# Last-row schedule of a fused adaLN attention and FFN block: attention tile 1 moved to the transpose banks, and the last-row work on all four compute engines reordered

A Trainium2 kernel in raw Bass, reviewed for correctness before it was run.

## The reference

~~~python
import numpy as np
import jax
import jax.numpy as jnp
def _softmax(x, axis=-1):
    return jax.nn.softmax(x, axis=axis)
def _gelu(x):
    return jax.nn.gelu(x, approximate=True)
def _silu(x):
    return jax.nn.silu(x)
def _sigmoid(x):
    return jax.nn.sigmoid(x)
def _layernorm(x, axis=-1, eps=1e-05):
    m = jnp.mean(x, axis=axis, keepdims=True)
    v = jnp.var(x, axis=axis, keepdims=True)
    return (x - m) / jnp.sqrt(v + eps)
def _scatter_add(tgt, idx, src, axis=0):
    return tgt.at[idx].add(src)
def _segment_sum(src, seg, n):
    return jax.ops.segment_sum(src, seg, n)
kernel_name = 'mk_adaln_d1_jaxref_r4_0bc225'
def setup_inputs(seed: int=0):
    np.random.seed(seed)
    _w = jnp.asarray
    def _L0_attn_setup():
        import jax, jax.numpy as jnp
        import numpy as np
        D_MODEL = 256
        N_HEAD = 8
        D_X = 64
        EPS = 1e-06
        key = jax.random.key(seed)
        ks = jax.random.split(key, 7)
        B, L = (4, 2048)
        x = jax.random.normal(ks[0], (B, L, D_MODEL), dtype=jnp.float32)
        s_qkv = 1.0 / np.sqrt(D_MODEL)
        w_qkv = jax.random.uniform(ks[1], (D_MODEL, 3 * N_HEAD * D_X), dtype=jnp.float32, minval=-s_qkv, maxval=s_qkv)
        b_qkv = jax.random.uniform(ks[2], (3 * N_HEAD * D_X,), dtype=jnp.float32, minval=-s_qkv, maxval=s_qkv)
        s_fc = 1.0 / np.sqrt(N_HEAD * D_X)
        w_fc = jax.random.uniform(ks[3], (N_HEAD * D_X, D_MODEL), dtype=jnp.float32, minval=-s_fc, maxval=s_fc)
        b_fc = jax.random.uniform(ks[4], (D_MODEL,), dtype=jnp.float32, minval=-s_fc, maxval=s_fc)
        gamma = jnp.ones((D_MODEL,), dtype=jnp.float32)
        beta = jnp.zeros((D_MODEL,), dtype=jnp.float32)
        return {'x': x, 'w_qkv': w_qkv, 'b_qkv': b_qkv, 'w_fc': w_fc, 'b_fc': b_fc, 'gamma': gamma, 'beta': beta}
    _L0_attn_in = _L0_attn_setup()
    def _L0_ffn_setup():
        import jax, jax.numpy as jnp
        import numpy as np
        DIM = 256
        def _reference_tuple_inner(x, W_r, W_k, W_v, mu_r, mu_k):
            B, T, C = x.shape
            x_prev = jnp.concatenate([jnp.zeros((B, 1, C), x.dtype), x[:, :-1, :]], axis=1)
            xr = mu_r * x + (1.0 - mu_r) * x_prev
            xk = mu_k * x + (1.0 - mu_k) * x_prev
            r = jax.nn.sigmoid(jnp.einsum('btc,dc->btd', xr, W_r))
            k = jnp.einsum('btc,dc->btd', xk, W_k)
            k_act = jnp.square(jax.nn.relu(k))
            out = r * jnp.einsum('btc,dc->btd', k_act, W_v)
            new_state = x[:, -1, :]
            return (out, new_state)
        key = jax.random.key(seed)
        ks = jax.random.split(key, 6)
        B, T, C = (8, 512, DIM)
        x = jax.random.normal(ks[0], (B, T, C), dtype=jnp.float32)
        s = 1.0 / np.sqrt(C)
        W_r = jax.random.uniform(ks[1], (C, C), jnp.float32, -s, s)
        W_k = jax.random.uniform(ks[2], (C, C), jnp.float32, -s, s)
        W_v = jax.random.uniform(ks[3], (C, C), jnp.float32, -s, s)
        mu_r = jax.random.uniform(ks[4], (C,), jnp.float32)
        mu_k = jax.random.uniform(ks[5], (C,), jnp.float32)
        return {'x': x, 'W_r': W_r, 'W_k': W_k, 'W_v': W_v, 'mu_r': mu_r, 'mu_k': mu_k}
    _L0_ffn_in = _L0_ffn_setup()
    _L0_c = _w((lambda *s: np.random.randn(*s).astype(np.float32) * 0.05)(8, 256))
    _L0_wmod = _w((lambda *s: np.random.randn(*s).astype(np.float32) * 0.05)(256, 6 * 256) * 256 ** (-0.5))
    _d = {'L0_attn_x': _L0_attn_in['x'], 'L0_attn_w_qkv': _L0_attn_in['w_qkv'], 'L0_attn_b_qkv': _L0_attn_in['b_qkv'], 'L0_attn_w_fc': _L0_attn_in['w_fc'], 'L0_attn_b_fc': _L0_attn_in['b_fc'], 'L0_attn_gamma': _L0_attn_in['gamma'], 'L0_attn_beta': _L0_attn_in['beta'], 'L0_ffn_W_r': _L0_ffn_in['W_r'], 'L0_ffn_W_k': _L0_ffn_in['W_k'], 'L0_ffn_W_v': _L0_ffn_in['W_v'], 'L0_ffn_mu_r': _L0_ffn_in['mu_r'], 'L0_ffn_mu_k': _L0_ffn_in['mu_k'], 'L0_c': _L0_c, 'L0_wmod': _L0_wmod}
    _x0 = _d['L0_attn_x']
    _d['L0_attn_x'] = jax.random.normal(jax.random.fold_in(jax.random.key(seed), 1), (8, 2048, 256), dtype=_x0.dtype)
    del _x0
    return _d
def reference(L0_attn_x, L0_attn_w_qkv, L0_attn_b_qkv, L0_attn_w_fc, L0_attn_b_fc, L0_attn_gamma, L0_attn_beta, L0_ffn_W_r, L0_ffn_W_k, L0_ffn_W_v, L0_ffn_mu_r, L0_ffn_mu_k, L0_c, L0_wmod):
    def _L0_attn_ref(x, w_qkv, b_qkv, w_fc, b_fc, gamma, beta):
        import jax, jax.numpy as jnp
        import numpy as np
        D_MODEL = 256
        N_HEAD = 8
        D_X = 64
        EPS = 1e-06
        B, L, D = x.shape
        H, dx = (N_HEAD, D_X)
        qkv = x @ w_qkv + b_qkv
        q, k, v = jnp.split(qkv, 3, axis=-1)
        q = q.reshape(B, L, H, dx).transpose(0, 2, 1, 3)
        k = k.reshape(B, L, H, dx).transpose(0, 2, 1, 3)
        v = v.reshape(B, L, H, dx).transpose(0, 2, 1, 3)
        scores = jnp.einsum('bhld,bhle->bhde', q, k) / jnp.sqrt(jnp.asarray(dx, x.dtype))
        attn = jax.nn.softmax(scores, axis=-1)
        out = jnp.einsum('bhld,bhde->bhle', v, attn)
        out = out.transpose(0, 2, 1, 3).reshape(B, L, H * dx)
        out = out @ w_fc + b_fc
        out = out + x
        mu = jnp.mean(out, axis=-1, keepdims=True)
        var = jnp.mean(jnp.square(out - mu), axis=-1, keepdims=True)
        out = (out - mu) * jax.lax.rsqrt(var + EPS) * gamma + beta
        return out
    def _L0_ffn_ref(x, W_r, W_k, W_v, mu_r, mu_k):
        import jax, jax.numpy as jnp
        import numpy as np
        DIM = 256
        def _reference_tuple_inner(x, W_r, W_k, W_v, mu_r, mu_k):
            B, T, C = x.shape
            x_prev = jnp.concatenate([jnp.zeros((B, 1, C), x.dtype), x[:, :-1, :]], axis=1)
            xr = mu_r * x + (1.0 - mu_r) * x_prev
            xk = mu_k * x + (1.0 - mu_k) * x_prev
            r = jax.nn.sigmoid(jnp.einsum('btc,dc->btd', xr, W_r))
            k = jnp.einsum('btc,dc->btd', xk, W_k)
            k_act = jnp.square(jax.nn.relu(k))
            out = r * jnp.einsum('btc,dc->btd', k_act, W_v)
            new_state = x[:, -1, :]
            return (out, new_state)
        return _reference_tuple_inner(x, W_r, W_k, W_v, mu_r, mu_k)[0]
    x = L0_attn_x
    mod = (_silu(L0_c) @ L0_wmod).reshape(L0_c.shape[0], 6, 1, -1)
    sa, ca, ga, sb, cb, gb = (mod[:, 0], mod[:, 1], mod[:, 2], mod[:, 3], mod[:, 4], mod[:, 5])
    ga = (2 * (ga >= 0) - 1) * jnp.maximum(jnp.abs(ga), 0.25)
    gb = (2 * (gb >= 0) - 1) * jnp.maximum(jnp.abs(gb), 0.25)
    h = _layernorm(x, axis=-1) * (1 + ca) + sa
    x = x + ga * _L0_attn_ref(h, L0_attn_w_qkv, L0_attn_b_qkv, L0_attn_w_fc, L0_attn_b_fc, L0_attn_gamma, L0_attn_beta)
    h = _layernorm(x, axis=-1) * (1 + cb) + sb
    x = x + gb * _L0_ffn_ref(h, L0_ffn_W_r, L0_ffn_W_k, L0_ffn_W_v, L0_ffn_mu_r, L0_ffn_mu_k)
    return x
_drawn_inputs = setup_inputs
def setup_inputs(seed=0):
    import zlib
    import numpy as np
    out = dict(_drawn_inputs(seed))
    spreads = {'L0_attn_gamma': (1.0, 0.2), 'L0_attn_beta': (0.0, 0.362)}
    factors = {'L0_attn_b_qkv': 5.515,
     'L0_attn_b_fc': 8.0,
     'L0_ffn_W_r': 8.0,
     'L0_ffn_W_k': 3.093,
     'L0_ffn_W_v': 2.83,
     'L0_ffn_mu_r': 8.0,
     'L0_ffn_mu_k': 5.086}
    for name, (base, spread) in spreads.items():
        noise = np.random.default_rng([zlib.crc32(name.encode()), seed]).standard_normal(out[name].shape)
        drawn = base * np.exp(spread * noise) if base else spread * noise
        out[name] = jnp.asarray(drawn.astype(out[name].dtype))
    for name, factor in factors.items():
        out[name] = (out[name] * factor).astype(out[name].dtype)
    return out
~~~

## The kernel before

This version passed the check below.

Parts that the change does not touch are left out, as marked.

~~~python
from contextlib import ExitStack
import concourse.bass as bass
from concourse import mybir
F32 = mybir.dt.float32
F32R = mybir.dt.float32r
ALU = mybir.AluOpType
ACT = mybir.ActivationFunctionType
AX = mybir.AxisListType.X
P = 128
def adaln_block(nc, x, w_qkv, b_qkv, w_fc, b_fc, gamma, beta, w_r, w_k, w_v, mu_r, mu_k, c, wmod, out):
    B, L, D = x.shape
    HD = w_fc.shape[0]
    DX = 64
    H = HD // DX
    KD = D // P
    NP = H // 2
    CT = 512
    CH = L // CT
    NT = CT // P
    LAST = D - 1
    QK = 2 * HD
    SM_SCALE = float(DX) ** -0.5
    EPS_LN, EPS_ATT = 1e-5, 1e-6
    assert (KD, NP, NT, CH) == (2, 4, 4, 4)
    x_v = x.rearrange("b (j t p) d -> b j p t d", p=P, t=NT)
    out_v = out.rearrange("b (j t p) d -> b j p t d", p=P, t=NT)
    with ExitStack() as ctx:
        def sb(name, shape):
            return ctx.enter_context(nc.sbuf_tensor(name, shape, F32))
        def part(name, shape):
            return ctx.enter_context(nc.sbuf_tensor(name, shape, F32R))
        def bank(name):
            return ctx.enter_context(nc.psum_tensor(name, [P, 512], F32))
        def sem(name):
            return ctx.enter_context(nc.semaphore(name))
        gram = bank("gram")
        tr = [bank(f"tr{h}") for h in range(KD)]
        att = [bank(f"att{q}") for q in range(2)]
        work = [bank(f"work{w}") for w in range(3)]
        def r_banks(alone):
            return (att[0], att[1]) if alone else (work[2], work[0])
        def k_banks(alone):
            return (gram, work[2]) if alone else (work[1], work[2])
        ident = sb("ident", [P, P])
        ident_c = sb("ident_c", [P, KD, D])
        last_c = sb("last_c", [P, D])
        neg_half, half, quarter, minus_one, eps_att = (
            sb(n, [P, NT]) for n in ("neg_half", "half", "quarter", "minus_one", "eps_att"))
        wqkv_sb = sb("wqkv_sb", [P, KD, 3 * HD])
        wqk_last = sb("wqk_last", [P, QK])
        bv_col = sb("bv_col", [P, NP])
        wfc_c = sb("wfc_c", [P, NP, D])
        w_rk_hi = part("w_rk_hi", [P, 2, KD, D])
        w_rk_lo = part("w_rk_lo", [P, 2, KD, D])
        w_v_t = sb("w_v_t", [P, KD, D])
        mu_col = sb("mu_col", [P, 2, KD])
        wv_t = sb("wv_t", [P, NP, D])
        th_c = sb("th_c", [P, KD * B])
        silu_u = sb("silu_u", [P, KD * B])
        silu = sb("silu", [P, KD * B])
        mod_col = sb("mod_col", [P, 8, B])
        vb_col = sb("vb_col", [P, NP, B])
        col8 = sb("col8", [B, 2])
        fc_mean = sb("fc_mean", [P, NP])
        scratch = nc.dram_tensor("row_scratch", [B, 5 * D + QK], F32)
# ... lines 66 to 82 left out
        attn = sb("attn", [P, NP, P])
        m_sb = sb("m_sb", [P, KD, D])
        x_in = sb("x_in", [P, CH, NT, D])
        xb = sb("xb", [P, CH, NT, D])
        z = sb("z", [P, 2, NT, D])
        z_t = sb("z_t", [P, CH, KD, CT])
        st_a = sb("st_a", [P, CH, NT, 6])
        ag_a = sb("ag_a", [P, CH, 8, NT])
# ... lines 91 to 114 left out
        NR = 5 * D + QK
        CB, CA, QB, GB = 0, D, 2 * D, 2 * D + QK
# ... lines 117 to 220 left out
        def _(sp):
# ... lines 222 to 246 left out
            def next_gb(b):
                sp.wait_ge(now_ready, b)
                load_gb(b)
            def store_y(b, j, alone=False):
                sp.wait_ge(y_ready, CH * b + j + 1)
                sp.dma_start(out_v[b, j], y_buf(j, alone)).then_inc(y_stored[j % 2], 16)
# ... lines 253 to 301 left out
        def _(pool):
# ... lines 303 to 338 left out
            def rstd_2(b, j):
# ... lines 340 to 343 left out
                nc.gpsimd.tensor_tensor(ag[:, 1], ag[:, 0], ag[:, 7], ALU.mult).then_inc(rs_2_ready, 1)
            def rstd_o(b, j):
                i, s = CH * b + j, j % 2
                pool.wait_ge(ssq_ready, i + 1)
                nc.gpsimd.tensor_tensor(ve_o[:, s], ssq[:, s], eps_att[:], ALU.add).then_inc(ve_o_done, 1)
                pool.wait_ge(ve_o_done, i + 1)
                nc.gpsimd.tensor_tensor(rs_o[:, s], ve_o[:, s], neg_half[:], ALU.pow).then_inc(rs_o_ready, 1)
            def make_xb(b, j, first=False):
                pool.wait_ge(x_loaded[j], 16 * (b + 1))
                pool.wait_ge(gates_loaded, 16 * (b + 1))
# ... lines 354 to 357 left out
            def prep_wv(b):
# ... lines 359 to 366 left out
                nc.gpsimd.tensor_copy(wv_aug[:, :, LAST], vb_col[:, :, b]).then_inc(wv_ready, 1)
            def low_xk(b, j, alone=False):
                i = CH * b + j
                pool.wait_ge(xk_hi_ready, i + 1)
                nc.gpsimd.tensor_tensor(xk_lo[:], mixed(j, alone)[1], xk_hi[:].bitcast(F32), ALU.subtract).then_inc(xk_lo_ready, 1)
            def add_y(b, j, alone=False):
                i, y_j = CH * b + j, y_buf(j, alone)
                pool.wait_ge(ro_ready, 2 * i + 2)
                nc.gpsimd.tensor_tensor(y_j, y_j, x2[:, j], ALU.add).then_inc(y_ready, 1)
            def row_steps(b, first, far):
                n = b + 1
                rstd_o(b, 0)
                if not first:
                    low_xk(b - 1, 3)
                    add_y(b - 1, 2)
                rstd_2(b, 0)
                if first:
                    rstd_o(b, 1)
                    rstd_a(n, 2)
                    rstd_2(b, 1)
                    low_xk(b, 0)
                    rstd_o(b, 2)
                    rstd_a(n, 3)
                    make_xb(n, 0)
                else:
                    prep_wv(n)
                    rstd_o(b, 1)
                    make_xb(n, 0)
                    rstd_2(b, 1)
                    make_xb(n, 1)
                    low_xk(b, 0)
                    rstd_o(b, 2)
                    add_y(b - 1, 3)
                rstd_2(b, 2)
                if first:
                    make_xb(n, 1)
                make_xb(n, 2)
                rstd_o(b, 3)
                low_xk(b, 1)
                if first:
                    prep_wv(n)
                rstd_2(b, 3)
                make_xb(n, 3)
                add_y(b, 0)
                if far:
                    rstd_a(n + 1, 0)
                low_xk(b, 2)
                if far:
                    rstd_a(n + 1, 1)
                add_y(b, 1)
                if far:
                    rstd_a(n + 1, 2)
                    rstd_a(n + 1, 3)
            def last_row(b):
                rstd_o(b, 0)
                low_xk(b - 1, 3)
                add_y(b - 1, 2)
                rstd_2(b, 0)
                rstd_o(b, 1)
                rstd_o(b, 2)
                rstd_2(b, 1)
                add_y(b - 1, 3)
                rstd_o(b, 3)
                low_xk(b, 0)
                rstd_2(b, 2)
                low_xk(b, 1)
                rstd_2(b, 3)
                low_xk(b, 2, alone=True)
                add_y(b, 0)
                low_xk(b, 3, alone=True)
                for j in range(1, CH):
                    add_y(b, j, alone=True)
            build_constants()
            for j in range(CH):
                rstd_a(0, j)
            pool.wait_ge(w_copied, 2)
            pool.wait_ge(vb_ready, 1)
            prep_wv(0)
            for j in range(CH):
                make_xb(0, j, first=True)
            rstd_a(1, 0)
            rstd_a(1, 1)
            row_steps(0, True, True)
            with pool.Fori(1, B - 2) as b:
                row_steps(b, False, True)
            row_steps(B - 2, False, False)
            last_row(B - 1)
        @block.scalar
        def _(act):
# ... lines 456 to 475 left out
            def copy_z_t(b, j):
                i = CH * b + j
                for h in range(KD):
                    act.wait_ge(z_turned, 2 * i + h + 1)
                    nc.scalar.activation(z_t[:, j, h], tr[h][:], ACT.Copy).then_inc(z_t_ready, 1)
            def copy_gram(b):
                act.wait_ge(z_used, CH * (b + 1))
                nc.scalar.activation(g_sb[:, 0], gram[:, 0:D], ACT.Copy)
                nc.scalar.activation(g_sb[:, 1, P:D], gram[:, D:D + P], ACT.Copy).then_inc(g_up_ready, 1)
            def copy_gram_low(b):
                act.wait_ge(gram_turned, b + 1)
                nc.scalar.activation(g_sb[:, 1, 0:P], gram[:, D + P:2 * D], ACT.Copy).then_inc(g_ready, 1)
            def copy_gq(b):
                for m in range(KD):
                    act.wait_ge(gq_done, 2 * b + m + 1)
                    nc.scalar.activation(gq[:, m], att[m][:], ACT.Copy).then_inc(gq_ready, 1)
            def exps(b):
                act.wait_ge(s_dif_ready, b + 1)
                nc.scalar.activation(s_exp[:], s_dif[:], ACT.Exp, scale=SM_SCALE).then_inc(exp_done, 1)
            def copy_pv(b):
                for g in range(2):
                    act.wait_ge(pv_done, 2 * b + g + 1)
                    nc.scalar.activation(pv_t[:, 2 * g:2 * g + 2].rearrange("p n d -> p (n d)"), att[g][:],
                                         ACT.Copy).then_inc(pv_ready, 1)
            def squares(b, j):
                i, s = CH * b + j, j % 2
                if j == CH - 1:
                    wait_past(act, y_ready, CH * b)
                for t in range(NT):
                    if t % 2 == 0:
                        act.wait_ge(att_done, 2 * i + t // 2 + 1)
                    sq = nc.scalar.activation(x2[:, j, t], att[t // 2][:, (t % 2) * D:(t % 2 + 1) * D], ACT.Square,
                                              scale=float(D) ** -0.5, accum_out=ssq[:, s, t:t + 1])
                sq.then_inc(ssq_ready, 1)
            def copy_h2(b, j):
                i = CH * b + j
                for h in range(KD):
                    act.wait_ge(z2_turned, 2 * i + h + 1)
                    nc.scalar.activation(h2t[:, h, 1 + j * CT:1 + (j + 1) * CT], tr[h][:], ACT.Identity,
                                         bias=mod_now[:, h:h + 1], scale=mod_now[:, 2 + h:3 + h]).then_inc(h2_ready, 1)
            def split_xr(b, j, alone=False):
                i = CH * b + j
                wait_past(act, r_done, 2 * i)
                act.wait_ge(xr_mixed, i + 1)
                nc.scalar.activation(xr_hi[:], mixed(j, alone)[0], ACT.Copy).then_inc(xr_hi_ready, 1)
            def split_xk(b, j, alone=False):
                i = CH * b + j
                wait_past(act, k_done, 2 * i)
                act.wait_ge(xk_mixed, i + 1)
                nc.scalar.activation(xk_hi[:], mixed(j, alone)[1], ACT.Copy).then_inc(xk_hi_ready, 1)
            def take_r(b, j, alone=False):
                i, y_j = CH * b + j, y_buf(j, alone)
                if not alone:
                    wait_past(act, y_stored[j % 2], 16 * (2 * b + j // 2))
                for q in range(2):
                    act.wait_ge(r_done, 2 * i + q + 1)
                    nc.scalar.activation(y_j[:, 2 * q:2 * q + 2].rearrange("p t d -> p (t d)"), r_banks(alone)[q][:],
                                         ACT.Tanh, scale=0.5).then_inc(th_ready, 1)
            def take_k(b, j, alone=False, halves=(0, 1)):
                i = CH * b + j
                for h in halves:
# ... lines 537 to 539 left out
                    act.wait_ge(k_pos_ready, 2 * i + h + 1)
                    nc.scalar.activation(k[:], k[:], ACT.Square).then_inc(k_sq_ready, 1)
                    act.wait_ge(k_sq_ready, 2 * i + h + 1)
                    nc.scalar.activation(k_hi[:, h], k[:], ACT.Copy).then_inc(k_hi_ready, 1)
            def prep_base_qk(b):
                act.wait_ge(prep_step, 2 * b + 2)
                for k in range(KD):
                    n = P if k < KD - 1 else P - 1
                    nc.scalar.activation(wqk_aug[0:n, k], wqk_last[0:n], ACT.Copy, scale=neg_d[0:n])
                    ins = nc.scalar.activation(res[0:n, k], ident_c[0:n, k], ACT.Copy, scale=d_now[0:n, k:k + 1])
# ... lines 550 to 557 left out
            def row_steps(b, first):
# ... lines 559 to 562 left out
                if first:
                    squares(b, 1)
                    copy_z_t(n, 1)
                    make_z2(b, 0)
                else:
                    take_r(b - 1, 3)
                    take_k(b - 1, 3)
                    make_z2(b, 0)
                    squares(b, 1)
                    copy_z_t(n, 1)
                copy_h2(b, 0)
                split_xr(b, 0)
                split_xk(b, 0)
                squares(b, 2)
                copy_z_t(n, 2)
                take_r(b, 0)
                make_z2(b, 1)
                take_k(b, 0)
                copy_h2(b, 1)
                squares(b, 3)
                make_z2(b, 2)
                split_xr(b, 1)
# ... lines 585 to 587 left out
                copy_gram_low(n)
                copy_h2(b, 2)
                take_r(b, 1)
                take_k(b, 1)
                copy_gq(n)
                split_xr(b, 2)
                split_xk(b, 2)
                make_z2(b, 3)
                exps(n)
                take_r(b, 2)
                take_k(b, 2, halves=(0,))
                copy_pv(n)
                take_k(b, 2, halves=(1,))
                copy_h2(b, 3)
                split_xr(b, 3)
                split_xk(b, 3)
            def last_row(b):
                squares(b, 0)
                take_r(b - 1, 3)
                take_k(b - 1, 3)
                squares(b, 1)
                make_z2(b, 0)
                squares(b, 2)
                copy_h2(b, 0)
                make_z2(b, 1)
                split_xr(b, 0)
                squares(b, 3)
                split_xk(b, 0)
                copy_h2(b, 1)
                make_z2(b, 2)
                take_r(b, 0)
                take_k(b, 0, halves=(0,))
                split_xr(b, 1)
                take_k(b, 0, halves=(1,))
                split_xk(b, 1)
                copy_h2(b, 2)
                make_z2(b, 3)
                take_r(b, 1, alone=True)
                split_xr(b, 2, alone=True)
                take_k(b, 1, alone=True, halves=(0,))
                split_xk(b, 2, alone=True)
                take_k(b, 1, alone=True, halves=(1,))
                copy_h2(b, 3)
                take_r(b, 2, alone=True)
                split_xr(b, 3, alone=True)
                take_k(b, 2, alone=True, halves=(0,))
                split_xk(b, 3, alone=True)
                take_k(b, 2, alone=True, halves=(1,))
                take_r(b, 3, alone=True)
                take_k(b, 3, alone=True)
            load_weights()
# ... lines 639 to 643 left out
            copy_z_t(0, 2)
            copy_weights(0, [(wv_t[:, 0:2], att[0]), (wv_t[:, 2:4], att[1])])
            copy_z_t(0, 3)
            copy_gram(0)
# ... lines 648 to 653 left out
            with act.Fori(1, B - 1) as b:
                row_steps(b, False)
            last_row(B - 1)
        @block.vector
        def _(dve):
            def make_silu():
# ... lines 660 to 662 left out
                dve.wait_ge(row8_step, 1)
                nc.vector.tensor_scalar(silu[:], silu_u[:], 0.5, None, ALU.mult).then_inc(silu_ready, 1)
            def take_mod_col(half, done):
                dve.wait_ge(done, 1)
# ... lines 667 to 671 left out
            def rows_a():
# ... lines 673 to 677 left out
                dve.wait_ge(row8_a_read, 1)
                nc.vector.tensor_scalar(col8[:, 1:2], col8[:, 0:1], 1.0 / D, None, ALU.mult).then_inc(row8_step, 1)
                dve.wait_ge(row8_step, 2)
                nc.vector.tensor_scalar(centred, centred, col8[:, 1:2], None,
                                        ALU.subtract).then_inc(row8_step, 1)
            def rows_bias():
# ... lines 684 to 689 left out
                for p in range(NP):
                    ins = nc.vector.tensor_scalar(vb_col[:, p], att[1][:, p * B:(p + 1) * B], bv_col[:, p:p + 1], None, ALU.add)
                ins.then_inc(vb_ready, 1)
            def rows_b():
                steps = 3
                for n in range(2):
                    src, size, sign = work[0][0:B, n * D:(n + 1) * D], tmp8[:, 2 * n], tmp8[:, 2 * n + 1]
                    nc.vector.tensor_scalar(sign, src, -1.0, None, ALU.mult).then_inc(row8_step, 1)
                    dve.wait_ge(row8_step, steps + 1)
                    nc.vector.tensor_tensor(size, sign, src, ALU.max).then_inc(row8_step, 1)
                    dve.wait_ge(row8_step, steps + 2)
                    nc.vector.tensor_scalar(sign, src, 0.0, 2.0, ALU.is_ge, ALU.mult).then_inc(row8_step, 1)
                    nc.vector.tensor_scalar(size, size, 0.25, None, ALU.max).then_inc(row8_step, 1)
                    dve.wait_ge(row8_step, steps + 4)
                    nc.vector.scalar_tensor_tensor(size, sign, -1.0, size, ALU.add, ALU.mult).then_inc(row8_step, 1)
# ... lines 705 to 707 left out
                nc.vector.tensor_tensor(row8[:, GB + D:GB + 2 * D], tmp8[:, 0], beta8, ALU.mult)
                nc.vector.tensor_scalar(row8[:, GB + 2 * D:NR], tmp8[:, 2], 0.5, None, ALU.mult).then_inc(row8_b_ready, 1)
            def centre_fc():
                dve.wait_ge(wfc_loaded, 16)
                nc.vector.tensor_reduce(fc_mean[:], wfc_c[:], AX, ALU.add).then_inc(fc_step, 1)
                dve.wait_ge(fc_step, 1)
                nc.vector.tensor_scalar(fc_mean[:], fc_mean[:], 1.0 / D, None, ALU.mult).then_inc(fc_step, 1)
                dve.wait_ge(fc_step, 2)
                for p in range(NP):
                    ins = nc.vector.tensor_scalar(wfc_c[:, p], wfc_c[:, p], fc_mean[:, p:p + 1], None, ALU.subtract)
                ins.then_inc(fc_ready, 1)
            def stats_a(b, j):
                i = CH * b + j
                dve.wait_ge(x_loaded[j], 16 * (b + 1))
                for t in range(NT):
                    ins = nc.vector.bn_stats(st_a[:, j, t], x_in[:, j, t])
                ins.then_inc(st_a_done, 1)
            def make_z(b, j, first=False):
                i = CH * b + j
                dve.wait_ge(rs_a_ready, i + 1)
                if not (first and j < 2):
                    dve.wait_ge(z_used, i - 1)
                for t in range(NT):
                    ins = nc.vector.tensor_scalar(z[:, j % 2, t, 0:LAST], x_in[:, j, t, 0:LAST], ag_a[:, j, 3, t:t + 1],
                                                  ag_a[:, j, 7, t:t + 1], ALU.subtract, ALU.mult)
                ins.then_inc(z_ready, 1)
            def make_x2(b, j, mixes=None):
                i, s = CH * b + j, j % 2
                wait_past(dve, xk_mixed, CH * b + (max(j - 1, 0) if mixes is None else mixes))
                dve.wait_ge(rs_o_ready, i + 1)
                for t in range(NT):
                    ins = nc.vector.scalar_tensor_tensor(t_buf[:, t], att[t // 2][:, (t % 2) * D:(t % 2 + 1) * D],
                                                         rs_o[:, s, t:t + 1], g_row[:], ALU.mult, ALU.mult)
                ins.then_inc(t_done, 1)
                dve.wait_ge(t_done, i + 1)
                dve.wait_ge(xb_ready, i + 1)
                nc.vector.tensor_tensor(x2[:, j], t_buf[:], xb[:, j], ALU.add).then_inc(x2_ready, 1)
            def stats_2(b, j):
                i, s = CH * b + j, j % 2
                dve.wait_ge(x2_ready, i + 1)
                for t in range(NT):
                    ins = nc.vector.bn_stats(st_2[:, s, t], x2[:, j, t])
                ins.then_inc(st_2_done, 1)
            def mix(b, j, made=None, alone=False):
                i = CH * b + j
                if not alone:
                    wait_past(dve, xr_lo_ready, i)
                    wait_past(dve, xk_lo_ready, i)
                dve.wait_ge(x2_ready, CH * b + (min(j + 2, CH) if made is None else made))
                dve.wait_ge(h2_ready, 2 * i + 2)
                prev = h2t[:, :, j * CT:(j + 1) * CT]
                nc.vector.tensor_tensor(dif, h2t[:, :, 1 + j * CT:1 + (j + 1) * CT], prev, ALU.subtract).then_inc(dif_done, 1)
                dve.wait_ge(dif_done, i + 1)
                for n, (dst, ready) in enumerate(zip(mixed(j, alone), (xr_mixed, xk_mixed))):
# ... lines 762 to 764 left out
                    ins.then_inc(ready, 1)
            def low_xr(b, j, alone=False):
                i = CH * b + j
                dve.wait_ge(xr_hi_ready, i + 1)
                nc.vector.tensor_tensor(xr_lo[:], mixed(j, alone)[0], xr_hi[:].bitcast(F32), ALU.subtract).then_inc(xr_lo_ready, 1)
            def low_k(b, j, alone=False):
                i = CH * b + j
                for h in range(KD):
                    dve.wait_ge(k_hi_ready, 2 * i + h + 1)
                    nc.vector.tensor_tensor(k_lo[:, h], k_banks(alone)[h][:], k_hi[:, h].bitcast(F32), ALU.subtract).then_inc(k_lo_ready, 1)
            def gate_o(b, j, alone=False):
                i, y_j = CH * b + j, y_buf(j, alone)
                dve.wait_ge(th_ready, 2 * i + 2)
# ... lines 778 to 781 left out
            def take_g(b):
# ... lines 783 to 785 left out
                dve.wait_ge(now_step, 3 * b + 1)
            def take_wvf(b, mixes=1):
                dve.wait_ge(x2_ready, CH * b + 2)
                wait_past(dve, xk_mixed, CH * b + mixes)
                dve.wait_ge(gb_loaded, 16 * (b + 1))
                nc.vector.tensor_tensor(wvf, w_v_t[:], rows[:, 2].unsqueeze(1).to_broadcast([P, KD, D]),
# ... lines 792 to 797 left out
            def prep_now(b):
                dve.wait_ge(ca_loaded, 16 * (b + 1))
                nc.vector.tensor_scalar(neg_d[:], rows[:, 3, LAST:D], -1.0, None, ALU.mult).then_inc(prep_step, 1)
                nc.vector.tensor_copy(d_now[:], mod_col[:, 2:4, b]).then_inc(prep_step, 1)
            def prep_qk(b):
# ... lines 803 to 845 left out
            def row_steps(b, first, far):
# ... lines 847 to 857 left out
                else:
                    prep_qk(n)
                    low_k(b - 1, 3)
                    make_z(n, 2)
                    make_x2(b, 1)
                    stats_2(b, 1)
                mix(b, 0)
                low_xr(b, 0)
                if first:
                    prep_qk(n)
                else:
                    gate_o(b - 1, 3)
                take_wvf(b)
                make_x2(b, 2)
                stats_2(b, 2)
                low_k(b, 0)
                make_z(n, 3)
                mix(b, 1)
                low_xr(b, 1)
                gate_o(b, 0)
                make_x2(b, 3)
                stats_2(b, 3)
                mix(b, 2)
                low_k(b, 1)
                if far:
                    stats_a(n + 1, 0)
                low_xr(b, 2)
                gate_o(b, 1)
                softmax_dif(n)
                if far:
                    stats_a(n + 1, 1)
                softmax_norm(n)
                if far:
                    make_z(n + 1, 0)
                    make_z(n + 1, 1)
                    stats_a(n + 1, 2)
                    stats_a(n + 1, 3)
                low_k(b, 2)
                make_m(n)
                mix(b, 3)
                gate_o(b, 2)
                low_xr(b, 3)
            def last_row(b):
                take_g(b)
                make_x2(b, 0)
                stats_2(b, 0)
                low_k(b - 1, 3)
                make_x2(b, 1)
                stats_2(b, 1)
                gate_o(b - 1, 3)
                make_x2(b, 2, mixes=0)
                mix(b, 0, made=3)
                stats_2(b, 2)
                low_xr(b, 0)
                make_x2(b, 3, mixes=1)
                mix(b, 1, made=4)
                stats_2(b, 3)
                low_xr(b, 1)
                take_wvf(b, mixes=2)
                low_k(b, 0)
                mix(b, 2, alone=True)
                low_xr(b, 2, alone=True)
                gate_o(b, 0)
                low_k(b, 1, alone=True)
                mix(b, 3, alone=True)
                low_xr(b, 3, alone=True)
                gate_o(b, 1, alone=True)
                low_k(b, 2, alone=True)
                gate_o(b, 2, alone=True)
                low_k(b, 3, alone=True)
                gate_o(b, 3, alone=True)
            make_silu()
            stats_a(0, 0)
            stats_a(0, 1)
            take_mod_col(0, mod_a_done)
# ... lines 933 to 963 left out
        def _(pe):
# ... lines 965 to 1001 left out
            def mod_b():
                pe.wait_ge(row8_a_read, 1)
                pe.wait_ge(wmod_b_loaded, 16)
                for n, m in enumerate((2, 5)):
                    for k in range(KD):
                        mm(work[0][0:B, n * D:(n + 1) * D], silu[:, k * B:(k + 1) * B], wmod_sb[:, k, m * D:(m + 1) * D],
                           start=(k == 0), stop=(k == KD - 1))
                mod_columns(1).then_inc(mod_b_done, 1)
            def turn_wv():
                pe.wait_ge(mod_col_ready, 2)
                pe.wait_ge(vb_ready, 1)
                for g in range(2):
                    for n in range(2):
                        p = 2 * g + n
                        for k in range(KD):
                            ins = nc.tensor.transpose(att[g][:, n * D + k * P:n * D + (k + 1) * P],
                                                      wqkv_sb[:, k, QK + p * P:QK + (p + 1) * P], ident[:])
                    ins.then_inc(w_turned, 1)
            def turn_ffn():
# ... lines 1021 to 1023 left out
                for n in range(3):
# ... lines 1025 to 1028 left out
                    ins.then_inc(w_turned, 1)
            def turn_and_gram(b, j, first=False):
                i = CH * b + j
                pe.wait_ge(z_ready, i + 1)
                if first or j == 1:
                    wait_past(pe, z_t_ready, 2 * i)
                elif j == 0:
                    wait_past(pe, h2_ready, 2 * CH * (b - 1))
                else:
                    pe.wait_ge(h2_ready, 2 * (CH * (b - 1) + j - 1))
                for h in range(KD):
                    for t in range(NT):
                        ins = nc.tensor.transpose(tr[h][:, t * P:(t + 1) * P], z[:, j % 2, t, h * P:(h + 1) * P], ident[:])
                    ins.then_inc(z_turned, 1)
                if j == 0 and not first:
                    pe.wait_ge(m_ready, b)
                for t in range(NT):
                    for k in range(KD):
                        ins = mm(gram[:, k * D:(k + 1) * D - k * P], z[:, j % 2, t, k * P:(k + 1) * P], z[:, j % 2, t, k * P:D],
                                 start=(j == 0 and t == 0 and k == 0), stop=(j == CH - 1 and t == NT - 1),
                                 skip_group_check=True)
                ins.then_inc(z_used, 1)
            def attention(b, j):
                i = CH * b + j
                pe.wait_ge(m_ready, b + 1)
                pe.wait_ge(z_t_ready, 2 * i + 2)
                wait_past(pe, t_done, i)
                for q in range(2):
                    for t in (2 * q, 2 * q + 1):
                        for k in range(KD):
                            ins = mm(att[q][:, (t % 2) * D:(t % 2 + 1) * D], z_t[:, j, k, t * P:(t + 1) * P], m_sb[:, k],
                                     start=(k == 0), stop=(k == KD - 1))
                    ins.then_inc(att_done, 1)
            def turn_z2(b, j, last=False):
                i = CH * b + j
                pe.wait_ge(z2_ready, i + 1)
                if not last and j < CH - 1:
                    pe.wait_ge(z_t_ready, 2 * (i + 1 + CH) + 2)
                else:
                    wait_past(pe, h2_ready, 2 * i)
                for h in range(KD):
                    for t in range(NT):
                        ins = nc.tensor.transpose(tr[h][:, t * P:(t + 1) * P], z2[:, t, h * P:(h + 1) * P], ident[:])
                    ins.then_inc(z2_turned, 1)
            def ffn_r(b, j, alone=False):
                i = CH * b + j
                pe.wait_ge(xr_lo_ready, i + 1)
                for q in range(2):
                    if alone:
                        pe.wait_ge(t_done, CH * (b + 1))
                    elif q == 1:
                        wait_past(pe, ro_ready, 2 * i - 1)
                    for t in (2 * q, 2 * q + 1):
                        tile = slice(t * P, (t + 1) * P)
                        for ch in range(KD):
# ... lines 1084 to 1086 left out
                    ins.then_inc(r_done, 1)
            def ffn_k(b, j, alone=False):
                i = CH * b + j
                pe.wait_ge(xk_lo_ready, i + 1)
                for dh in range(KD):
                    if dh == 0 and not alone:
                        wait_past(pe, ro_ready, 2 * i)
                    elif not alone:
                        pe.wait_ge(th_ready, 2 * i + 1)
                    rows_dh = slice(dh * P, (dh + 1) * P)
# ... lines 1097 to 1100 left out
                    ins.then_inc(k_done, 1)
            def ffn_out(b, j, alone=False):
                i = CH * b + j
                pe.wait_ge(now_ready, b + 1)
# ... lines 1105 to 1119 left out
            def gram_q(b):
                pe.wait_ge(g_ready, b + 1)
                pe.wait_ge(qk_ready, b + 1)
                pe.wait_ge(edge_loaded, 32 * (b + 1))
                wait_past(pe, t_done, CH * b)
                for m in range(KD):
                    for k in range(KD):
# ... lines 1127 to 1135 left out
            def wv_attn(b):
                pe.wait_ge(attn_ready, b + 1)
                pe.wait_ge(wv_ready, b + 1)
                for p in range(NP):
                    ins = mm(att[p // 2][:, (p % 2) * D:(p % 2 + 1) * D], attn[:, p], wv_aug[:, p], start=True, stop=True)
                    if p % 2:
                        ins.then_inc(pv_done, 1)
            def make_m(b):
                pe.wait_ge(pv_ready, 2 * b + 2)
                for k in range(KD):
                    for p in range(NP):
                        ins = mm(gram[:, k * D:(k + 1) * D], pv_t[:, p, k * P:(k + 1) * P], wfc_c[:, p], start=(p == 0), stop=(p == NP - 1))
                ins.then_inc(m_done, 1)
            def row_steps(b, first):
                n = b + 1
                attention(b, 0)
                turn_and_gram(n, 0)
                if not first:
                    ffn_r(b - 1, 3)
                    ffn_k(b - 1, 3)
                attention(b, 1)
                if not first:
                    ffn_out(b - 1, 3)
                turn_and_gram(n, 1)
                turn_z2(b, 0)
                attention(b, 2)
                turn_and_gram(n, 2)
                ffn_r(b, 0)
                ffn_k(b, 0)
                turn_z2(b, 1)
                attention(b, 3)
                ffn_out(b, 0)
                turn_and_gram(n, 3)
                turn_z2(b, 2)
                turn_gram(n)
                ffn_r(b, 1)
                ffn_k(b, 1)
                gram_q(n)
                ffn_out(b, 1)
                scores(n)
                ffn_r(b, 2)
                ffn_k(b, 2)
                wv_attn(n)
                turn_z2(b, 3)
                make_m(n)
                ffn_out(b, 2)
            def last_row(b):
                attention(b, 0)
                ffn_r(b - 1, 3)
                ffn_k(b - 1, 3)
                attention(b, 1)
                ffn_out(b - 1, 3)
                attention(b, 2)
                turn_z2(b, 0, last=True)
                attention(b, 3)
                turn_z2(b, 1, last=True)
                ffn_r(b, 0)
                ffn_k(b, 0)
                turn_z2(b, 2, last=True)
                ffn_r(b, 1, alone=True)
                ffn_out(b, 0)
                ffn_k(b, 1, alone=True)
                turn_z2(b, 3, last=True)
                ffn_r(b, 2, alone=True)
                ffn_out(b, 1, alone=True)
                ffn_k(b, 2, alone=True)
                ffn_r(b, 3, alone=True)
                ffn_out(b, 2, alone=True)
                ffn_k(b, 3, alone=True)
                ffn_out(b, 3, alone=True)
            turn_c()
            mod_a()
            biases()
# ... lines 1209 to 1225 left out
            with pe.Fori(1, B - 1) as b:
                row_steps(b, False)
            last_row(B - 1)
_INS = ['L0_attn_x', 'L0_attn_w_qkv', 'L0_attn_b_qkv', 'L0_attn_w_fc', 'L0_attn_b_fc', 'L0_attn_gamma', 'L0_attn_beta',
        'L0_ffn_W_r', 'L0_ffn_W_k', 'L0_ffn_W_v', 'L0_ffn_mu_r', 'L0_ffn_mu_k', 'L0_c', 'L0_wmod']
def kernel(**inputs):
# ... lines 1232 to 1237 left out
    for name in _INS:
        a = _np.ascontiguousarray(inputs[name])
        arrays[f"in_{name}_dram"] = a
        args.append(nc.dram_tensor(f"in_{name}_dram", a.shape, _mybir.dt.from_np(a.dtype), kind="ExternalInput").ap())
    shape = arrays["in_L0_attn_x_dram"].shape
    args.append(nc.dram_tensor("out_0_dram", shape, _mybir.dt.float32, kind="ExternalOutput").ap())
# ... lines 1244 to 1247 left out
~~~

## The change

The last batch row has no following row whose Gram work fills the gaps, so its attention tiles wait on one pair of PSUM banks. The change puts the output of attention tile 1 into the `tr` pair, which is idle at that point. Tile 1 can then start without waiting for tile 0 to be drained. Squares, residual build, statistics and reciprocal roots of the last row are brought forward on ScalarE, VectorE and GpSimd, and the previous row's remaining `add_y` and FFN work moves behind them.

~~~diff
--- before.py
+++ after.py
@@ -40,8 +40,10 @@
         def r_banks(alone):
             return (att[0], att[1]) if alone else (work[2], work[0])
         def k_banks(alone):
             return (gram, work[2]) if alone else (work[1], work[2])
+        def att_banks(j, alone):
+            return tr if alone and j == 1 else att
         ident = sb("ident", [P, P])
         ident_c = sb("ident_c", [P, KD, D])
         last_c = sb("last_c", [P, D])
         neg_half, half, quarter, minus_one, eps_att = (
@@ -419,17 +421,17 @@
                     rstd_a(n + 1, 3)
             def last_row(b):
                 rstd_o(b, 0)
                 low_xk(b - 1, 3)
-                add_y(b - 1, 2)
+                rstd_o(b, 1)
                 rstd_2(b, 0)
-                rstd_o(b, 1)
                 rstd_o(b, 2)
                 rstd_2(b, 1)
-                add_y(b - 1, 3)
+                add_y(b - 1, 2)
                 rstd_o(b, 3)
                 low_xk(b, 0)
                 rstd_2(b, 2)
+                add_y(b - 1, 3)
                 low_xk(b, 1)
                 rstd_2(b, 3)
                 low_xk(b, 2, alone=True)
                 add_y(b, 0)
@@ -496,16 +498,16 @@
                 for g in range(2):
                     act.wait_ge(pv_done, 2 * b + g + 1)
                     nc.scalar.activation(pv_t[:, 2 * g:2 * g + 2].rearrange("p n d -> p (n d)"), att[g][:],
                                          ACT.Copy).then_inc(pv_ready, 1)
-            def squares(b, j):
+            def squares(b, j, alone=False):
                 i, s = CH * b + j, j % 2
                 if j == CH - 1:
                     wait_past(act, y_ready, CH * b)
                 for t in range(NT):
                     if t % 2 == 0:
                         act.wait_ge(att_done, 2 * i + t // 2 + 1)
-                    sq = nc.scalar.activation(x2[:, j, t], att[t // 2][:, (t % 2) * D:(t % 2 + 1) * D], ACT.Square,
+                    sq = nc.scalar.activation(x2[:, j, t], att_banks(j, alone)[t // 2][:, (t % 2) * D:(t % 2 + 1) * D], ACT.Square,
                                               scale=float(D) ** -0.5, accum_out=ssq[:, s, t:t + 1])
                 sq.then_inc(ssq_ready, 1)
             def copy_h2(b, j):
                 i = CH * b + j
@@ -602,21 +604,21 @@
                 split_xr(b, 3)
                 split_xk(b, 3)
             def last_row(b):
                 squares(b, 0)
+                squares(b, 1, alone=True)
                 take_r(b - 1, 3)
                 take_k(b - 1, 3)
-                squares(b, 1)
                 make_z2(b, 0)
                 squares(b, 2)
                 copy_h2(b, 0)
                 make_z2(b, 1)
                 split_xr(b, 0)
                 squares(b, 3)
                 split_xk(b, 0)
                 copy_h2(b, 1)
+                take_r(b, 0)
                 make_z2(b, 2)
-                take_r(b, 0)
                 take_k(b, 0, halves=(0,))
                 split_xr(b, 1)
                 take_k(b, 0, halves=(1,))
                 split_xk(b, 1)
@@ -730,14 +732,14 @@
                 for t in range(NT):
                     ins = nc.vector.tensor_scalar(z[:, j % 2, t, 0:LAST], x_in[:, j, t, 0:LAST], ag_a[:, j, 3, t:t + 1],
                                                   ag_a[:, j, 7, t:t + 1], ALU.subtract, ALU.mult)
                 ins.then_inc(z_ready, 1)
-            def make_x2(b, j, mixes=None):
+            def make_x2(b, j, mixes=None, alone=False):
                 i, s = CH * b + j, j % 2
                 wait_past(dve, xk_mixed, CH * b + (max(j - 1, 0) if mixes is None else mixes))
                 dve.wait_ge(rs_o_ready, i + 1)
                 for t in range(NT):
-                    ins = nc.vector.scalar_tensor_tensor(t_buf[:, t], att[t // 2][:, (t % 2) * D:(t % 2 + 1) * D],
+                    ins = nc.vector.scalar_tensor_tensor(t_buf[:, t], att_banks(j, alone)[t // 2][:, (t % 2) * D:(t % 2 + 1) * D],
                                                          rs_o[:, s, t:t + 1], g_row[:], ALU.mult, ALU.mult)
                 ins.then_inc(t_done, 1)
                 dve.wait_ge(t_done, i + 1)
                 dve.wait_ge(xb_ready, i + 1)
@@ -900,19 +902,19 @@
             def last_row(b):
                 take_g(b)
                 make_x2(b, 0)
                 stats_2(b, 0)
+                make_x2(b, 1, mixes=0, alone=True)
+                stats_2(b, 1)
                 low_k(b - 1, 3)
-                make_x2(b, 1)
-                stats_2(b, 1)
+                make_x2(b, 2, mixes=0)
                 gate_o(b - 1, 3)
-                make_x2(b, 2, mixes=0)
                 mix(b, 0, made=3)
+                low_xr(b, 0)
                 stats_2(b, 2)
-                low_xr(b, 0)
                 make_x2(b, 3, mixes=1)
+                stats_2(b, 3)
                 mix(b, 1, made=4)
-                stats_2(b, 3)
                 low_xr(b, 1)
                 take_wvf(b, mixes=2)
                 low_k(b, 0)
                 mix(b, 2, alone=True)
@@ -1047,23 +1049,30 @@
                         ins = mm(gram[:, k * D:(k + 1) * D - k * P], z[:, j % 2, t, k * P:(k + 1) * P], z[:, j % 2, t, k * P:D],
                                  start=(j == 0 and t == 0 and k == 0), stop=(j == CH - 1 and t == NT - 1),
                                  skip_group_check=True)
                 ins.then_inc(z_used, 1)
-            def attention(b, j):
+            def attention(b, j, alone=False):
                 i = CH * b + j
                 pe.wait_ge(m_ready, b + 1)
                 pe.wait_ge(z_t_ready, 2 * i + 2)
-                wait_past(pe, t_done, i)
+                if not alone:
+                    wait_past(pe, t_done, i)
+                elif j == 1:
+                    pe.wait_ge(h2_ready, 2 * CH * b)
+                else:
+                    pe.wait_ge(t_done, i - (j == 2))
                 for q in range(2):
                     for t in (2 * q, 2 * q + 1):
                         for k in range(KD):
-                            ins = mm(att[q][:, (t % 2) * D:(t % 2 + 1) * D], z_t[:, j, k, t * P:(t + 1) * P], m_sb[:, k],
+                            ins = mm(att_banks(j, alone)[q][:, (t % 2) * D:(t % 2 + 1) * D], z_t[:, j, k, t * P:(t + 1) * P], m_sb[:, k],
                                      start=(k == 0), stop=(k == KD - 1))
                     ins.then_inc(att_done, 1)
             def turn_z2(b, j, last=False):
                 i = CH * b + j
                 pe.wait_ge(z2_ready, i + 1)
-                if not last and j < CH - 1:
+                if last and j == 0:
+                    pe.wait_ge(t_done, CH * b + 2)
+                elif not last and j < CH - 1:
                     pe.wait_ge(z_t_ready, 2 * (i + 1 + CH) + 2)
                 else:
                     wait_past(pe, h2_ready, 2 * i)
                 for h in range(KD):
@@ -1180,15 +1189,15 @@
                 make_m(n)
                 ffn_out(b, 2)
             def last_row(b):
                 attention(b, 0)
+                attention(b, 1, alone=True)
                 ffn_r(b - 1, 3)
                 ffn_k(b - 1, 3)
-                attention(b, 1)
+                attention(b, 2, alone=True)
                 ffn_out(b - 1, 3)
-                attention(b, 2)
                 turn_z2(b, 0, last=True)
-                attention(b, 3)
+                attention(b, 3, alone=True)
                 turn_z2(b, 1, last=True)
                 ffn_r(b, 0)
                 ffn_k(b, 0)
                 turn_z2(b, 2, last=True)
~~~

## The check

The check is the build for the chip, then a run in the instruction-level simulator with its race detector on. The run must end, and the outputs must be finite and agree with the reference within bounds. The ways it can end:

A. it passes
B. a data race: two accesses to the same memory (SBUF, PSUM or DRAM) that nothing orders, a PSUM bank conflict among them
C. a semaphore race: a wait that different increments can meet, or an increment or clear that is not ordered with a wait and can change what the wait sees
D. deadlock or hang: instructions wait on each other for ever, whether the build finds the cycle, the simulator stops, or the run times out
E. NaN or inf turns up in an output or on the way
F. wrong values: finite, but they differ from the reference by more than the check allows
G. a read of memory that was never written or still holds another tile's data, or an access out of bounds
H. the build refuses the kernel: no space, an operand or instruction that the hardware rules do not allow, or a check of the builder such as low-precision accumulation
I. the chip stops the program with an error

## The review, before the run

Take `b = 7`, so `CH*b = 28` and the last-row tiles have i = 28..31.

**PSUM banks (safe).**
- `tr` was last written by `turn_z2(6,3)` and drained by `copy_h2(6,3)`. `pe.wait_ge(h2_ready, 2 * CH * b)` waits for 56, which is that drain.
- `attention(7,2)` reuses `att` after `t_done` 29. `make_x2(7,0)` depends on `squares(7,0)` through `ssq_ready` and `rs_o_ready`, so both readers are finished.
- `attention(7,3)` waits for `t_done` 31. `turn_z2(7,0)` waits for 30, so `tr` is free again.
- ScalarE, VectorE and TensorE all pick the banks through `att_banks(j, alone)`. Only j=1 differs, and all three pass `alone=True` for it.

**Small slots (safe).** `ssq`, `ve_o` and `rs_o` alternate on `j % 2`. `squares(7,2)` follows `t_done` 29, and `squares(7,3)` follows `t_done` 31. `squares(7,1)` follows `t_done` 28 through `attention(7,0)`.

**`x2` (not safe).** It is indexed `x2[:, j]` with no row parity. `squares` uses it as the output of the Square, `make_x2` then writes the residual there, and `add_y(b-1, j)` is the last reader of the old row. Only j=3 has an explicit guard, `wait_past(act, y_ready, CH * b)`. The other tiles relied on program order.

- **j=1.** Before the change `squares(7,1)` came after `take_r(6,3)`, which waits for `y_stored[1]` and hence for `add_y(6,1)`. `attention(7,1)` also waited for `t_done` 29, which follows `rstd_o(7,0)`, queued on GpSimd behind `add_y(6,1)`. Both chains are gone. The visible waits reach GpSimd only up to `low_xk(6,2)`, one step before `add_y(6,1)`. The ScalarE write and the GpSimd read of `x2[:,1]` are unordered.

- **j=2.** GpSimd now runs `rstd_o(b, 2)`, `rstd_2(b, 1)`, `add_y(b - 1, 2)`. `rstd_o(7,2)` waits for `ssq_ready` 31, so `squares(7,2)` has already overwritten `x2[:,2]` when `add_y(6,2)` reads it. The same `rs_o_ready` 31 releases `make_x2(7,2)` on VectorE. That call waits for `xk_mixed`, `rs_o_ready`, `t_done` and `xb_ready`, never `y_ready`, and writes `x2[:,2]`. Nothing orders this write against `add_y(6,2)`.
  The two should overlap. VectorE does four PSUM ops of 256 elements first, about 1.6 µs by the VectorE page of the Trainium skill. GpSimd does a few [P,4] ops and then a 1024-element two-input add of over 2 µs.

- **j=3.** `rstd_o(b, 3)` now precedes `add_y(b - 1, 3)`. It waits for `ssq_ready` 32, whose last increment comes from `squares(7,3)`. That waits for `y_ready` 28. Each `add_y` adds 1, so 28 needs `add_y(6,3)`, which sits behind `rstd_o(7,3)` in the GpSimd queue. ScalarE and GpSimd wait on each other for ever.

**Which comes first.** The unordered `x2` accesses execute before GpSimd reaches `rstd_o(7,3)`. A detector that reports during the run stops at `x2[:,1]`, or at the latest at `x2[:,2]`. If it only reports at the end, the hang shows instead.

**Other waits.** `low_k(6,3)` after `make_x2(7,1)` makes no cycle, since `take_k(6,3)` needs nothing from it. `make_x2(7,1, mixes=0)` waits for `xk_mixed` 28, already reached by `mix(6,3)`. `mix(7,0, made=3)` follows `make_x2(7,2)`. Shapes, dtypes and matmul start flags are unchanged, and `tr` has the same [P, 512] shape as `att`.

**Least trust.** GpSimd `last_row`: moving `add_y(b-1, 2)` and `add_y(b-1, 3)` behind `rstd_o` of the same tile index breaks the reuse order of `x2`.

Chances: A 1%, B 59%, C 1%, D 36%, E 0.5%, F 1.5%, G 0.5%, H 0.4%, I 0.1%.

Forecast: B

## The result

The version failed with a data race.

~~~text
RaceCondition: Single-core race (core 0)
WRITE(x2) without proper synchronization with prior op READ(x2) which is Pool instruction #780, but this WRITE is only synchronized with Pool instructions through #779.
Prior Instruction I-1053 :  PL TensorTensor wait:S[ro_ready]>=52 out=[dt.float32@y_set+1024:[[2048, 128], [1, 1024]]] in=[dt.float32@y_set+1024:[[2048, 128], [1, 1024]], dt.float32@x2_set+1024:[[4096, 128], [1, 1024]]] op=AluOpType.add  update:S[y_ready]++1
Current Instruction I-1694 : ACT Activation wait:S[att_done]>=59 out=[dt.float32@x2_set+1024:[[4096, 128], [1, 256]], dt.float32@ssq_set+4:[[8, 128], [1, 1]]] in=[dt.float32@tr0_set:[[512, 128], [1, 256]], 0, 0.0625, 0] func=ActivationFunctionType.Square 
~~~

## The repair

A later version passed the same check. Against the failing version:

~~~diff
--- before.py
+++ after.py
@@ -418,25 +418,25 @@
                 add_y(b, 1)
                 if far:
                     rstd_a(n + 1, 2)
                     rstd_a(n + 1, 3)
             def last_row(b):
                 rstd_o(b, 0)
                 low_xk(b - 1, 3)
                 rstd_o(b, 1)
                 rstd_2(b, 0)
+                add_y(b - 1, 2)
                 rstd_o(b, 2)
                 rstd_2(b, 1)
-                add_y(b - 1, 2)
+                add_y(b - 1, 3)
                 rstd_o(b, 3)
                 low_xk(b, 0)
                 rstd_2(b, 2)
-                add_y(b - 1, 3)
                 low_xk(b, 1)
                 rstd_2(b, 3)
                 low_xk(b, 2, alone=True)
                 add_y(b, 0)
                 low_xk(b, 3, alone=True)
                 for j in range(1, CH):
                     add_y(b, j, alone=True)
             build_constants()
             for j in range(CH):
@@ -495,24 +495,27 @@
                 act.wait_ge(s_dif_ready, b + 1)
                 nc.scalar.activation(s_exp[:], s_dif[:], ACT.Exp, scale=SM_SCALE).then_inc(exp_done, 1)
             def copy_pv(b):
                 for g in range(2):
                     act.wait_ge(pv_done, 2 * b + g + 1)
                     nc.scalar.activation(pv_t[:, 2 * g:2 * g + 2].rearrange("p n d -> p (n d)"), att[g][:],
                                          ACT.Copy).then_inc(pv_ready, 1)
             def squares(b, j, alone=False):
                 i, s = CH * b + j, j % 2
-                if j == CH - 1:
+                if alone:
+                    act.wait_ge(xb_ready, i + 1)
+                elif j == CH - 1:
                     wait_past(act, y_ready, CH * b)
+                sq_out = x_in if alone else x2
                 for t in range(NT):
                     if t % 2 == 0:
                         act.wait_ge(att_done, 2 * i + t // 2 + 1)
-                    sq = nc.scalar.activation(x2[:, j, t], att_banks(j, alone)[t // 2][:, (t % 2) * D:(t % 2 + 1) * D], ACT.Square,
+                    sq = nc.scalar.activation(sq_out[:, j, t], att_banks(j, alone)[t // 2][:, (t % 2) * D:(t % 2 + 1) * D], ACT.Square,
                                               scale=float(D) ** -0.5, accum_out=ssq[:, s, t:t + 1])
                 sq.then_inc(ssq_ready, 1)
             def copy_h2(b, j):
                 i = CH * b + j
                 for h in range(KD):
                     act.wait_ge(z2_turned, 2 * i + h + 1)
                     nc.scalar.activation(h2t[:, h, 1 + j * CT:1 + (j + 1) * CT], tr[h][:], ACT.Identity,
                                          bias=mod_now[:, h:h + 1], scale=mod_now[:, 2 + h:3 + h]).then_inc(h2_ready, 1)
             def split_xr(b, j, alone=False):
@@ -603,23 +606,23 @@
                 copy_h2(b, 3)
                 split_xr(b, 3)
                 split_xk(b, 3)
             def last_row(b):
                 squares(b, 0)
                 squares(b, 1, alone=True)
                 take_r(b - 1, 3)
                 take_k(b - 1, 3)
                 make_z2(b, 0)
-                squares(b, 2)
+                squares(b, 2, alone=True)
                 copy_h2(b, 0)
                 make_z2(b, 1)
                 split_xr(b, 0)
-                squares(b, 3)
+                squares(b, 3, alone=True)
                 split_xk(b, 0)
                 copy_h2(b, 1)
                 take_r(b, 0)
                 make_z2(b, 2)
                 take_k(b, 0, halves=(0,))
                 split_xr(b, 1)
                 take_k(b, 0, halves=(1,))
                 split_xk(b, 1)
                 copy_h2(b, 2)
@@ -737,18 +740,20 @@
                 i, s = CH * b + j, j % 2
                 wait_past(dve, xk_mixed, CH * b + (max(j - 1, 0) if mixes is None else mixes))
                 dve.wait_ge(rs_o_ready, i + 1)
                 for t in range(NT):
                     ins = nc.vector.scalar_tensor_tensor(t_buf[:, t], att_banks(j, alone)[t // 2][:, (t % 2) * D:(t % 2 + 1) * D],
                                                          rs_o[:, s, t:t + 1], g_row[:], ALU.mult, ALU.mult)
                 ins.then_inc(t_done, 1)
                 dve.wait_ge(t_done, i + 1)
                 dve.wait_ge(xb_ready, i + 1)
+                if alone:
+                    dve.wait_ge(y_ready, CH * (b - 1) + j + 1)
                 nc.vector.tensor_tensor(x2[:, j], t_buf[:], xb[:, j], ALU.add).then_inc(x2_ready, 1)
             def stats_2(b, j):
                 i, s = CH * b + j, j % 2
                 dve.wait_ge(x2_ready, i + 1)
                 for t in range(NT):
                     ins = nc.vector.bn_stats(st_2[:, s, t], x2[:, j, t])
                 ins.then_inc(st_2_done, 1)
             def mix(b, j, made=None, alone=False):
                 i = CH * b + j
@@ -900,24 +905,24 @@
                 gate_o(b, 2)
                 low_xr(b, 3)
             def last_row(b):
                 take_g(b)
                 make_x2(b, 0)
                 stats_2(b, 0)
                 make_x2(b, 1, mixes=0, alone=True)
                 stats_2(b, 1)
                 low_k(b - 1, 3)
-                make_x2(b, 2, mixes=0)
+                make_x2(b, 2, mixes=0, alone=True)
                 gate_o(b - 1, 3)
                 mix(b, 0, made=3)
                 low_xr(b, 0)
                 stats_2(b, 2)
-                make_x2(b, 3, mixes=1)
+                make_x2(b, 3, mixes=1, alone=True)
                 stats_2(b, 3)
                 mix(b, 1, made=4)
                 low_xr(b, 1)
                 take_wvf(b, mixes=2)
                 low_k(b, 0)
                 mix(b, 2, alone=True)
                 low_xr(b, 2, alone=True)
                 gate_o(b, 0)
                 low_k(b, 1, alone=True)
~~~

## Which parts matter

Each of these was run through the same check:

- the repair without its part at lines 746 to 746 (from `nc.vector.tensor_tensor(x2[:, j], t_buf[:], xb[:, j], ALU.add).then_in`) of the failing version: passed the check
- the repair without its part at lines 909 to 914 (from `make_x2(b, 2, mixes=0)`) of the failing version: passed the check
- the repair without its part at lines 427 to 429 (from `rstd_o(b, 2)`) of the failing version: deadlocked ("DeadlockException: Deadlock detected! / simulate(): machine quiescent with 26 timeline(s) still parked — deadlock: /   core 0 I-1128: parked on SemWait { wait: SyncWait { sync_type: semaphore, id: 182, ant_name: Some("xk_hi_ready"), wait_mode: sem_ge_imm, wait_value: Some(30), wait_reg: None }, receive_overhead_ns: 35 }")
- only the part of the repair at lines 427 to 429 (from `rstd_o(b, 2)`) of the failing version: failed with a data race, as before
- only the part of the repair at lines 433 to 506 (from `add_y(b - 1, 3)`) of the failing version: failed with a data race, as before
- only the part of the repair at lines 612 to 616 (from `squares(b, 2)`) of the failing version: failed with a data race, as before

## Why

The fault is reuse of `x2`, which is indexed `x2[:, j]` with no row parity. For each row, `squares` throws its Square output into `x2[:, j]`, `make_x2` puts the residual there, and `add_y` reads it last.

**Decoding the message.** The write waits for `S[att_done]>=59`. `squares` waits for `2 * i + t // 2 + 1`, so t = 0 and i = 29, which is row 7, tile 1. Its input `tr0_set` is the new bank of that tile. The read waits for `S[ro_ready]>=52`. `add_y` waits for `2 * i + 2`, so i = 25, which is row 6, tile 1. Both operands sit at `x2_set+1024`, which is `x2[:, 1]`.

**Why nothing orders them.** At least two chains did so before the change; the old place of `attention(7,1)` behind `ffn_k(6,3)`, and so behind `low_xk(6,3)` on GpSimd, made a further one.
- ScalarE ran `squares(b, 1)` after `take_r(b - 1, 3)`. That call waits for `y_stored[1]` to reach 16 * 13, and the 13th odd-tile store is that of `add_y(6,1)`.
- `attention(7,1)` waited for `t_done` 29. That follows `rstd_o(7,0)`, which is queued on GpSimd behind `add_y(6,1)`.

The change moves the squares ahead of `take_r`, moves `attention(7,1)` ahead of `ffn_k(6,3)` and replaces the `t_done` wait with `pe.wait_ge(h2_ready, 2 * CH * b)`, which guards only `tr`. In the last `row_steps`, with `far` false, `low_xk(b, 2)` stands directly before `add_y(b, 1)`. ScalarE is ordered behind the former through `k_done`, which fits "only synchronized with Pool instructions through #779".

**Two more faults, by reading.**
- `add_y(6,2)` stands behind `rstd_o(7,2)`. `squares(7,2)` has therefore already overwritten `x2[:, 2]`, and `make_x2(7,2)` races with the read.
- `add_y(6,3)` stands behind `rstd_o(7,3)`, which needs `squares(7,3)`. That waits for `y_ready` 28, which only `add_y(6,3)` supplies. This cycle was not reached in the failing run, and the body of `wait_past` is left out.

**The repair.** It has three working pieces.
- `sq_out = x_in if alone else x2` sends the throwaway Square into `x_in`, after `act.wait_ge(xb_ready, i + 1)` shows that `make_xb` has read it. The conflicting write to `x2[:, 1]` is gone, so this removes the reported pair.
- `squares(b, 2, alone=True)` and its tile-3 twin extend that to tiles 2 and 3. Without the flag on tile 2, `squares(7,2)` could still overwrite what `add_y(6,2)` reads (removal not run).
- `add_y(b - 1, 2)` and `add_y(b - 1, 3)` go back ahead of `rstd_o(b, 2)` and `rstd_o(b, 3)`. `make_x2` then waits for `rs_o_ready` from a GpSimd instruction behind the matching `add_y`.

The first part of the reorder alone (the old `add_y(b - 1, 3)` still in place), the part with the `xb_ready` wait and the `sq_out` definition alone (which also deletes that old call), and the `alone=True` flags on `squares` alone each still raced. In all three, `squares(7,1)` still writes `x2`. In the second, by reading, another pair left is `make_x2(7,2)` against `add_y(6,2)`. The messages of those runs are not printed.

**What is not needed.** The part holding the new `y_ready` wait in `make_x2` could go, and so could the `alone=True` on its calls for tiles 2 and 3, each removed on its own. For those tiles the flag does nothing but turn on that wait. GpSimd order plus `rs_o_ready` already covers it.

**The deadlock run.** Dropping lines 427 to 429 while keeping the next part deletes the old `add_y(b - 1, 3)` without adding the new one. `y_ready` then stands at 27. By reading, VectorE's `make_x2(7,3)`, which precedes `mix(7,1)`, waits for 28. GpSimd's `low_xk(7,1)` waits for `xk_hi_ready` 30, which needs `mix(7,1)`, and GpSimd's next `add_y` stands behind it. That hang comes from where the parts were cut. It confirms neither the failing version's own cycle nor that the order alone is indispensable.

## On a chip

Yes. The overview page of the Trainium skill says that engines run in parallel and that unsynchronised access to the same memory is a real hazard, so ScalarE can overwrite `x2[:, 1]` before GpSimd adds it into the output. By the code, `x2[:, 2]` is overwritten before `add_y(6,2)` reads it in any case, and the wait on `y_ready` 28 would then hang the kernel. None of this was run on a chip.

## The review in hindsight

The review was right. The deciding step was to list `x2` as a buffer without row parity and then ask, tile by tile, what ordered the new `squares` behind the old `add_y`. For j=1 it named two lost chains and the last GpSimd step still covered, "only up to `low_xk(6,2)`, one step before `add_y(6,1)`". That is the pair and the boundary in the message.

It also found the j=3 cycle and still chose the race, because `squares(7,1)` executes before GpSimd reaches `rstd_o(7,3)`. The run settled that order. The cycle itself was not reached.

One step was unnecessary: the estimate that the j=2 accesses "should overlap". The message speaks of missing synchronisation, not of times, and j=1 needed no such estimate.

## What to carry to other kernels

When an instruction is moved earlier or a wait is replaced, list every buffer that the old wait protected, not only the one the new wait names. Here the new `h2_ready` wait guarded the `tr` banks, while the old `t_done` wait and the old place behind `take_r` had also guarded `x2`. A throwaway output beside an accumulator is still a write, so give it a buffer whose last reader has provably finished. When an engine's queue is reordered, check that the last reader of a slot stays ahead of the step that lets the next writer go.
